# A change to a kernel

A Trainium2 kernel in raw Bass. Each change is traced through the code before it is run; then its result is given, and at the end why.

## The inputs

From the reference program:

~~~python
kernel_name = 'mk_gnn_preln_d4_gnn_r32_db1a64'
~~~

The reference program's inputs, by name, type and shape:

~~~text
x: float32 [3125, 256]
src: int32 [53125]
dst: int32 [53125]
edge_attr_3: float32 [53125, 3]
edge_type_3: int32 [53125]
edge_weight: float32 [53125]
node_type_4: int32 [3125]
L0_gnn_W: float32 [256, 256]
L0_gnn_b: float32 [256]
L0_gnn_W1: float32 [256, 256]
L0_gnn_b1: float32 [256]
L0_gnn_W2: float32 [256, 256]
L0_gnn_b2: float32 [256]
L1_gnn_W: float32 [256, 256]
L1_gnn_b: float32 [256]
L2_gnn_W_Q: float32 [3, 4, 8, 32, 32]
L2_gnn_W_K: float32 [3, 4, 8, 32, 32]
L2_gnn_W_V: float32 [3, 4, 8, 32, 32]
L2_gnn_W_E: float32 [3, 3, 8, 32, 32]
L2_gnn_mu: float32 [3, 8, 3]
L2_gnn_Wo: float32 [3, 256, 256]
L2_gnn_bo: float32 [3, 256]
L2_gnn_ln1_g: float32 [3, 256]
L2_gnn_ln1_b: float32 [3, 256]
L2_gnn_ln2_g: float32 [3, 256]
L2_gnn_ln2_b: float32 [3, 256]
L2_gnn_w1: float32 [3, 256, 1024]
L2_gnn_b1: float32 [3, 1024]
L2_gnn_w2: float32 [3, 1024, 256]
L2_gnn_b2: float32 [3, 256]
L2_gnn_out_g: float32 [256]
L2_gnn_out_b: float32 [256]
L3_gnn_W: float32 [256, 256]
L3_gnn_a_src: float32 [8, 32]
L3_gnn_a_dst: float32 [8, 32]
L3_gnn_edge_W: float32 [256, 3]
L3_gnn_edge_b: float32 [256]
L3_gnn_bias: float32 [256]
~~~

## The kernel

This version passes the check below. Parts that the changes do not touch are left out, as marked.

~~~python
import concourse.bass as bass
from concourse import mybir
from contextlib import ExitStack
F32 = mybir.dt.float32
I32 = mybir.dt.int32
U8 = mybir.dt.uint8
ALU = mybir.AluOpType
ACT = mybir.ActivationFunctionType
AX = mybir.AxisListType
P = 128
N = 3125
NB = 25
NP = NB * P
D = 256
H = 8
HD = D // H
# ... lines 17 to 25 left out
KT = 4
# ... lines 27 to 29 left out
U = 5
WT = 16
WP, WQ, WG = WT // 2, WT // 4, NT // WT
# ... lines 33 to 36 left out
SRC, DST = 0, 1
assert NPR % (2 * GP) == 0 and NB % U == 0 and T % 22 == 0 and NT % WT == 0 and NT % 4 == 0 and CH <= P
def wait(eng, sem, value):
    if isinstance(value, int) and value <= 0:
        return
    eng.wait_ge(sem, value)
    if not isinstance(value, int):
        eng.nop(nofuse=True)
def at(tensor, index):
    if isinstance(index, int):
        return tensor[:, index, :]
    return tensor[:, bass.ds(index, 1), :].rearrange("p a b -> p (a b)")
def spread(ap, axis, count):
    shape = list(ap.shape)
    shape.insert(axis, count)
    return ap.unsqueeze(axis).broadcast_to(shape)
def load_blocks(nc, engine, c, first, count):
    _, blocks = nc.values_load_multi_w_load_instructions(
        c.block_i[0:1, bass.ds(first + GP, count)], engines=[engine], min_val=0, max_val=NB - 1,
        skip_runtime_bounds_check_because="the table of blocks holds none above NB - 1")
    return blocks
class Stage:
# ... lines 59 to 70 left out
    def sb(self, name, shape, dt=F32):
        return self.stack.enter_context(self.nc.sbuf_tensor(f"{self.name}_{name}", shape, dt))
    def ps(self, name, shape, dt=F32):
        return self.stack.enter_context(self.nc.psum_tensor(f"{self.name}_{name}", shape, dt))
    def sem(self, name):
        self.sems.append(self.stack.enter_context(self.nc.semaphore(f"{self.name}_{name}")))
        return self.sems[-1]
# ... lines 78 to 81 left out
        filled, counted, made = st.sem("filled"), st.sem("counted"), st.sem("made")
        count_i, turns_i = st.sb("count_i", [P, P], I32), st.sb("turns_i", [P, NPR], I32)
        part_i, eighth_i = st.sb("part_i", [P, 1], I32), st.sb("eighth_i", [P, 1], I32)
        part, eighth, within = (st.sb(x, [P, 1]) for x in ("part", "eighth", "within"))
        split = st.sem("split")
        block = st.block()
        @block.gpsimd
        def _(pool):
            pool.memset(c.ident[:, :], 0.0).then_inc(filled, 1)
            pool.memset(c.ones[:, :], 1.0).then_inc(filled, 1)
            pool.memset(c.blank[:, :], 0.0)
            pool.iota(count_i[:, :], pattern=[[1, P]], base=0, channel_multiplier=0)
            pool.iota(turns_i[:, :], pattern=[[1, NPR]], base=0, channel_multiplier=0)
            pool.iota(part_i[:, :], pattern=[[1, 1]], base=0, channel_multiplier=1).then_inc(counted, 1)
            pool.wait_ge(filled, 2)
            pool.affine_select(out=c.ident[:, :], in_=c.ident[:, :], compare_op=ALU.not_equal, fill=1.0, base=0,
                               pattern=[[-1, P]], channel_multiplier=1)
# ... lines 99 to 120 left out
        cleared, landed, packed, counted, summed, stored = (
            st.sem(x) for x in ("cleared", "landed", "packed", "counted", "summed", "stored"))
        block = st.block()
        whole = E // T
        cut = whole // 16 * 16
# ... lines 126 to 163 left out
        def _(pe):
            pe.wait_ge(counted, NB + 1)
            pe.matmul(total[:, :], c.ones[:, :], less[:, :], start=True, stop=True).then_inc(summed, 1)
def pair_tables(st, c):
    size, size_i, nothing = st.sb("size", [P, NB]), st.sb("size_i", [P, NB], I32), st.sb("nil", [P, NB])
    offset, step = st.sb("offset", [P, NB + 1]), st.sb("step", [P, NB + 1])
    reached, stepped = st.sb("reached", [P, NPR, NB + 1]), st.sb("stepped", [P, NPR, NB + 1])
    start = st.sb("start", [P, NPR])
    done, tables_ready = st.sem("done"), st.sem("tables_ready")
    def steps(dve):
        count = [0]
        def then(instruction):
            count[0] += 1
            instruction.then_inc(done, 1)
            dve.wait_ge(done, count[0])
# ... lines 179 to 203 left out
        _, starts = nc.values_load_multi_w_load_instructions(
            c.start_i[0:1, i:i + K], engines=[mybir.EngineType.SP], min_val=0, max_val=E,
            skip_runtime_bounds_check_because="the table of starts holds none above E")
# ... lines 207 to 217 left out
        sums, turned = st.ps("sums", [NB, P]), st.ps("turned", [P, NB])
        total = st.sb("total", [NB, P])
        split, marked, hot, used, tallied, flipped = (
            st.sem(x) for x in ("split", "marked", "hot", "used", "tallied", "flipped"))
        landed, blanked = st.sem("landed"), st.sem("blanked")
        tabulate, tables_ready = pair_tables(st, c)
        block = st.block()
        @block.sync
        def _(sp):
            for k in range(KT):
                sp.dma_start(c.sum_rows[k].rearrange("(p t) f -> p (t f)", p=P), c.blank[:, :]).then_inc(blanked, 16)
            sp.wait_ge(tables_ready, 1)
            fetch_pairs(nc, sp, c, landed)
            sp.wait_ge(landed, 16 * NPR)
            sp.wait_ge(blanked, 16 * KT)
# ... lines 233 to 259 left out
        def _(pe):
            for g in range(T // C):
                wait(pe, hot, g + 1)
                for k in range(C):
                    t = g * C + k
                    last = pe.matmul(sums[:, :], highs[g % 2][:, k, :], lows[g % 2][:, k, :], start=t == 0,
                                     stop=t == T - 1)
                last.then_inc(used, 1)
            pe.wait_ge(tallied, 1)
            pe.transpose(turned[:, :], total[:, :], c.ident[0:NB, 0:NB]).then_inc(flipped, 1)
# ... lines 270 to 272 left out
        safe, rooted = st.sem("safe"), st.sem("rooted")
        full, seen = st.sb("full", [P, NB]), st.sb("seen", [P, NB])
        block = st.block()
        @block.vector
        def _(dve):
            dve.tensor_scalar(full[:, :], degree, 1.0, None, ALU.add).then_inc(safe, 1)
            dve.wait_ge(safe, 1)
            dve.memset(degree, 0.0)
            dve.tensor_scalar(seen[:, :], full[:, :], 0.0, None, ALU.is_gt)
            dve.tensor_scalar(full[:, :], full[:, :], 1e-30, None, ALU.max).then_inc(safe, 1)
            dve.wait_ge(safe, 2)
            dve.reciprocal(full[:, :], full[:, :]).then_inc(safe, 1)
            dve.wait_ge(rooted, 1)
            dve.tensor_tensor(c.dinv[:, o, :], c.dinv[:, o, :], seen[:, :], ALU.mult)
        @block.scalar
        def _(act):
            act.wait_ge(safe, 3)
            act.activation(c.dinv[:, o, :], full[:, :], ACT.Sqrt).then_inc(rooted, 1)
def load_pairs(nc, c):
    with Stage(nc, "meta") as st:
        done = st.sem("done")
# ... lines 294 to 305 left out
        flipped, keyed, placed, split, clipped_ready, filled, stored = (
            st.sem(x) for x in ("flipped", "keyed", "placed", "split", "clipped_ready", "filled", "stored"))
        block = st.block()
# ... lines 309 to 324 left out
            def then(instruction):
                count[0] += 1
                instruction.then_inc(done, 1)
                dve.wait_ge(done, count[0])
# ... lines 329 to 386 left out
        def _(act):
            for f in range(4):
                last = act.activation(fields[:, f, :, :], c.raw[:, :, :, 4 + f], ACT.Copy)
            last.then_inc(split, 1)
def normalize(nc, c, name, source, target, relu=False, gain=None, bias=None, add_to=None):
    with Stage(nc, name) as st:
        stats = st.sb("stats", [P, NB, 6])
        mean, var, gap = st.sb("mean", [P, NB]), st.sb("var", [P, NB]), st.sb("gap", [P, NB])
        scaled = [st.sb(f"scaled{s}", [P, D]) for s in range(U)]
        done, safe, rooted, counted = st.sem("done"), st.sem("safe"), st.sem("rooted"), st.sem("counted")
        centered, gained, biased, ended = (st.sem(x) for x in ("centered", "gained", "biased", "ended"))
        block = st.block()
# ... lines 399 to 401 left out
            def then(instruction):
                count[0] += 1
                instruction.then_inc(done, 1)
                dve.wait_ge(done, count[0])
# ... lines 406 to 447 left out
        def _(act):
            act.wait_ge(safe, 1)
            act.activation(gap[:, :], var[:, :], ACT.Sqrt).then_inc(rooted, 1)
# ... lines 451 to 468 left out
def linear(nc, c, name, source, weights, columns, finish, after=None):
    with Stage(nc, name) as st:
        here, here_ready = [st.sb(f"here{s}", [P, D]) for s in range(2)], st.sem("here_ready")
        turned = [st.sb(f"turned{s}", [P, 2, P]) for s in range(2)]
        flips = [st.ps(f"flips{s}", [P, 2, P]) for s in range(2)]
        product = [st.ps(f"product{s}", [P, columns]) for s in range(2)]
        flipped, turned_ready, product_ready, product_free = (
            st.sem(x) for x in ("flipped", "turned_ready", "product_ready", "product_free"))
        stored = st.sem("stored")
        block = st.block()
# ... lines 479 to 481 left out
            def flip(t, s):
                wait(pe, here_ready, t + 1)
                for k in range(2):
                    last = pe.transpose(flips[s][:, k, :], here[s][:, k * P:(k + 1) * P], c.ident[:, :])
                last.then_inc(flipped, 1)
# ... lines 487 to 515 left out
        def _(dve):
            def end(t, s):
                wait(dve, product_ready, t + 1)
                finish(dve, t, s, product[s]).then_inc(product_free, 1)
            each_block(dve, end)
        if after is not None:
            @block.sync
            def _(sp):
                sp.wait_ge(product_free, NB + 2)
                after(sp, stored)
def two_layers(nc, c, name, source, w1, b1, chunks, func, w2, finish):
    with Stage(nc, name) as st:
        here, here_ready = [st.sb(f"here{s}", [P, D]) for s in range(2)], st.sem("here_ready")
        turned = [st.sb(f"turned{s}", [P, 2, P]) for s in range(2)]
        hidden = [st.sb(f"hidden{s}", [P, chunks, P]) for s in range(2)]
        flips = st.ps("flips", [P, 2, P])
        before = [st.ps(f"before{s}", [P, chunks, P]) for s in range(2)]
        product = [st.ps(f"product{s}", [P, D]) for s in range(2)]
        flipped, turned_ready, before_ready, hidden_ready, product_ready, product_free = (
            st.sem(x) for x in ("flipped", "turned_ready", "before_ready", "hidden_ready", "product_ready",
                                "product_free"))
        block = st.block()
# ... lines 538 to 540 left out
            def flip(t, s):
                wait(pe, here_ready, t + 1)
                wait(pe, turned_ready, t + 1)
                for k in range(2):
                    last = pe.transpose(flips[:, k, :], here[s][:, k * P:(k + 1) * P], c.ident[:, :])
                last.then_inc(flipped, 1)
# ... lines 547 to 553 left out
            def down(t, s):
                wait(pe, hidden_ready, t + 1)
                wait(pe, product_free, t + 1)
                for j in range(chunks):
                    last = pe.matmul(product[s][:, :], hidden[s][:, j, :], w2[:, j, :], start=j == 0,
                                     stop=j == chunks - 1)
                last.then_inc(product_ready, 1)
# ... lines 561 to 573 left out
        def _(act):
# ... lines 575 to 577 left out
            def through(t, s):
                wait(act, before_ready, t + 1)
                for j in range(chunks):
                    last = act.activation(hidden[s][:, j, :], before[s][:, j, :], func, bias=b1[:, j:j + 1])
                last.then_inc(hidden_ready, 1)
# ... lines 583 to 590 left out
        def _(dve):
            def end(t, s):
                wait(dve, product_ready, t + 1)
                finish(dve, t, s, product[s]).then_inc(product_free, 1)
            each_block(dve, end)
def spread_sum(nc, c, name):
    ring, hots = 4, 3
    with Stage(nc, name) as st:
# ... lines 599 to 610 left out
        cleared, lowered, identical, spare, hot_ready, same_ready, repeated, moved, row_ready, counted = (
            st.sem(x) for x in ("cleared", "lowered", "identical", "spare", "hot_ready", "same_ready", "repeated",
                                "moved", "row_ready", "counted"))
        mixed_ready, taken, turned, packed, message_ready, delivered = (
# ... lines 615 to 618 left out
        block = st.block()
# ... lines 620 to 638 left out
        def _(sp):
            def load_wide(g):
                if g < WG:
                    wait(sp, repeated, (g - 1) * WQ)
                    wait(sp, same_ready, (g - 1) * WQ)
                    own = c.source_rows[g * WT:(g + 1) * WT, :].rearrange("(a t) e -> a (t e)", a=1)
# ... lines 645 to 648 left out
            for n in range(quads):
                own = slice(n * 4 * P, (n + 1) * 4 * P)
# ... lines 651 to 656 left out
            for s in range(2):
                for stored in (hot_stored, turn_stored):
                    sp.wait_ge(stored[s], 16 * (quads // 2))
        @block.vector
        def _(dve):
            def mark(n):
                wait(dve, mixed_ready, n - hots + 1)
                wait(dve, packed, n - hots + 1)
                dve.tensor_tensor(hot[n % hots][:, :, :], spread(c.count[:, :], 1, 4),
                                  spread(c.local[:, 4 * n:4 * n + 4], 2, P), ALU.is_equal).then_inc(hot_ready, 1)
# ... lines 667 to 679 left out
            def move(n):
                own = slice(4 * n, 4 * n + 4)
# ... lines 682 to 684 left out
            def place(n):
                own = slice(4 * n, 4 * n + 4)
                dve.wait_ge(moved, n + 1)
                dve.tensor_tensor(row_of[:, own], repeats[:, own], c.source[:, own], ALU.add).then_inc(row_ready, 1)
            def tally(j, b):
                dve.wait_ge(turned, j + 1)
                wait(dve, counted, j)
                to = c.degree[:, bass.ds(b, 1)]
                dve.tensor_tensor(to, to, number[:, j:j + 1], ALU.add).then_inc(counted, 1)
# ... lines 694 to 712 left out
        def _(act):
            def deliver(n):
                for i in range(2):
# ... lines 716 to 718 left out
                    act.activation(rows[n % ring][:, 2 * i:2 * i + 2, :], message[n % 2][:, 2 * i:2 * i + 2, :], ACT.Copy
                                   ).then_inc(delivered, 1)
            for n in range(quads):
                act.wait_ge(mixed_ready, n + 1)
                wait(act, message_ready, 2 * (n - 1))
                act.activation(share[n % 2][:, :, :], mixed[n % 2][:, :, 0, :], ACT.Copy).then_inc(taken, 1)
                if n >= 2:
                    act.wait_ge(turn_stored[n % 2], 16 * (n // 2))
                for i in range(2):
                    j = 2 * n + i
                    act.activation(turn8[n % 2][:, 2 * i * P:2 * (i + 1) * P].rearrange("p (u e) -> p u e", u=2),
                                   mixed[n % 2][:, 2 * i:2 * i + 2, 1, :], ACT.Copy, accum_out=number[:, j:j + 1]
                                   ).then_inc(turned, 1)
# ... lines 732 to 736 left out
                act.activation(hot8[n % 2][:, :], hot[n % hots][:, :, :].rearrange("p u n -> p (u n)"), ACT.Copy
# ... lines 738 to 740 left out
        def _(pe):
            def mix(n):
# ... lines 743 to 745 left out
                wait(pe, turned, 2 * (n - 1))
# ... lines 747 to 750 left out
            def send(n, b):
                pe.wait_ge(taken, n + 1)
                for i in range(2):
                    wait(pe, delivered, 2 * (n - 2) + i + 1)
                    for k in range(2):
                        u = 2 * i + k
                        last = pe.matmul(message[n % 2][:, u, :], share[n % 2][:, u, :], at(c.q, b[i])[:, 0:D],
                                         start=True, stop=True)
                    last.then_inc(message_ready, 1)
            pe.wait_ge(identical, 1)
            mix(0)
            for n in range(quads):
                if n % 4 == 0:
                    blocks = load_blocks(nc, mybir.EngineType.PE, c, 2 * n, 8)
# ... lines 765 to 786 stand in the diff
            def then(instruction):
# ... lines 788 to 803 stand in the diff
        rows = [st.sb(f"rows{s}", [P, 4, D]) for s in range(ring)]
        hot = [st.sb(f"hot{s}", [P, 4, P]) for s in range(hots_held)]
        sums = [st.ps(f"sums{s}", [P, 512]) for s in range(held)]
        fields = [st.sb(f"fields{s}", [4, WT, P]) for s in range(2)]
        code = [st.sb(f"code{s}", [P, 4, D]) for s in range(2)]
        code_ps = [st.ps(f"code_ps{s}", [P, 2, D]) for s in range(2)]
        landed = [st.sem(f"landed{s}") for s in range(ring)]
        hot_ready, sums_ready, added, cleared, coded, code_ready = (
            st.sem(x) for x in ("hot_ready", "sums_ready", "added", "cleared", "coded", "code_ready"))
        code_stored, fields_landed = ([st.sem(f"{x}{s}") for s in range(2)] for x in ("code_stored", "fields"))
        block = st.block()
        @block.gpsimd
        def _(pool):
            for n in range(NT // 4):
                wait(pool, sums_ready, 2 * (n - ring + 1))
                for u in range(4):
                    t = 4 * n + u
                    pool.indirect_dma_start(rows[n % ring][:, u, :], None, table,
                                            bass.IndirectOffsetOnAxis(ap=c.index[:, t:t + 1], axis=0)
# ... lines 823 to 826 left out
        def _(dve):
            def mark(n):
                wait(dve, sums_ready, 2 * (n - hots_held + 1))
                dve.tensor_tensor(hot[n % hots_held][:, :, :], spread(c.count[:, :], 1, 4),
                                  spread(c.local[:, 4 * n:4 * n + 4], 2, P), ALU.is_equal).then_inc(hot_ready, 1)
            def add(j, b):
# ... lines 833 to 837 left out
                to = at(target, b)[:, 0:D]
                dve.tensor_tensor(to, to, sums[j % held][:, 0:D], ALU.add).then_inc(added, 1)
            def shift(j):
# ... lines 841 to 843 left out
                dve.scalar_tensor_tensor(code[j // 2 % 2][:, j % 2 * 2:j % 2 * 2 + 2, :], code_ps[j % 2][:, :, :],
                                         0.0, spread(offset, 1, 2), ALU.max, ALU.add).then_inc(code_ready, 1)
# ... lines 846 to 900 left out
def fetch(nc, name, copies):
    with Stage(nc, name) as st:
        landed = st.sem("landed")
        block = st.block()
        @block.sync
        def _(sp):
            for to, source in copies:
                sp.dma_start(to, source).then_inc(landed, 16)
            sp.wait_ge(landed, 16 * len(copies))
def attend(nc, c, name, table, width, values, typed, spare=()):
    index_of = c.typed_index if typed else c.index[:, :]
    held, codes = 3, 4
    with Stage(nc, name) as st:
# ... lines 914 to 919 left out
        turned = [st.sb(f"turned{k}", [P, 4, P]) for k in range(2)]
# ... lines 921 to 928 left out
        gap, fall, diag = st.sb("gap", [H, 1]), st.sb("fall", [H, 1]), st.sb("diag", [H, H])
# ... lines 930 to 937 left out
        if not typed:
            code = [st.sb(f"code{k}", [P, 4, D]) for k in range(codes)]
            code_landed = [st.sem(f"code_landed{k}") for k in range(codes)]
            summed, joined = st.sem("summed"), st.sem("joined")
        landed = [st.sem(f"landed{s}") for s in range(ring)]
# ... lines 943 to 952 left out
        block = st.block()
# ... lines 954 to 967 left out
        def _(sp):
# ... lines 969 to 976 left out
            def load_pens(n):
                wait(sp, zz_ready, n - 1)
                wait(sp, shrink_ready, n - 2)
                own = c.mask_rows[n * WT:(n + 1) * WT, 0:4 * P]
# ... lines 981 to 998 left out
        def _(dve):
            def product(n, q):
# ... lines 1001 to 1106 left out
            for n in range(WG + 1):
                m = n - 1
                more, chain, tail = n < WG, m >= 0, m >= 1
                if chain:
                    blocks = load_blocks(nc, mybir.EngineType.DVE, c, max(m - 1, 0) * WP, 2 * WP if tail else WP)
                    before, now = blocks[0:WP], blocks[-WP:]
# ... lines 1113 to 1178 left out
        def _(act):
# ... lines 1180 to 1193 left out
            def drop(m):
                if m >= 1:
                    wait(act, gap_ready, m)
                    act.activation(fall[:, :], gap[:, :], ACT.Exp, scale=c.linked[:, m:m + 1]).then_inc(fall_ready, 1)
# ... lines 1198 to 1218 left out
        def _(pe):
            def ask(n, q, b):
                quad = n * WQ + q
                wait(pe, turned_ready, quad + 1)
# ... lines 1223 to 1251 left out
            def unflatten(m):
# ... lines 1253 to 1257 left out
                pe.transpose(below_ps, zz[:, :], c.ident[:, :]).then_inc(below_ready, 1)
# ... lines 1259 to 1289 left out
                total(m, 4)
                total(m, 5)
            for j in range(6, WP):
                total(WG - 1, j)
class Buffers:
    pass
def matrix(w):
    return w.rearrange("(k p) n -> p k n", p=P)
def row(v, n):
# ... lines 1299 to 1309 stand in the diff
            return dve.tensor_scalar(at(c.q, t)[:, 0:D], product[:, :], c.dinv[:, SRC, bass.ds(t, 1)] if not
# ... lines 1311 to 1328 stand in the diff
        block = st.block()
        @block.vector
        def _(dve):
            count = [0]
            def then(instruction):
                count[0] += 1
                instruction.then_inc(done, 1)
                dve.wait_ge(done, count[0])
            then(dve.tensor_tensor(c.h[:, :, :], c.acc[:, :, 0:D], c.q[:, :, 0:D], ALU.add))
            then(dve.tensor_tensor(c.h[:, :, :], c.h[:, :, :], spread(c.dinv[:, DST, :], 2, D), ALU.mult))
            then(dve.tensor_tensor(c.h[:, :, :], c.h[:, :, :], spread(bias[:, :], 1, NB), ALU.add))
            then(dve.tensor_scalar(c.h[:, :, :], c.h[:, :, :], 0.0, None, ALU.max))
# ... lines 1341 to 1357 stand in the diff
    types, kinds = a["L2_gnn_W_Q"].shape[1], a["L2_gnn_W_E"].shape[1]
    table = c.kv_rows.rearrange("(y n) w -> n y w", y=kinds)
    parts = 2 + kinds
    with Stage(nc, f"qkv{layer}") as st:
        weights = st.sb("weights", [P, H, parts, HD])
        with Stage(nc, f"fold{layer}") as sf:
            wk, wk_t = sf.sb("wk", [P, H, HD]), sf.sb("wk_t", [HD, H, P])
            we, scale = sf.sb("we", [HD, H, kinds, HD]), sf.sb("scale", [HD, H, kinds])
            flips, folded = sf.ps("flips", [HD, H, P]), sf.ps("folded", [P, 2, 512])
            landed, scaled, flipped, turned, folded_ready = (
                sf.sem(x) for x in ("landed", "scaled", "flipped", "turned", "folded_ready"))
# ... lines 1369 to 1371 left out
            def _(sp):
                for t in range(types):
                    r = slice(t * HD, (t + 1) * HD)
                    for to, name in ((weights[r, :, 0, :], "W_Q"), (weights[r, :, 1, :], "W_V"), (wk[r, :, :], "W_K")):
                        sp.dma_start(to, a[f"L2_gnn_{name}"][layer, t, :, :, :].rearrange("h d e -> d h e")
# ... lines 1377 to 1380 left out
                sp.dma_start(scale[:, :, :].rearrange("p h y -> p (h y)"),
# ... lines 1382 to 1385 left out
            def _(pe):
                pe.wait_ge(landed, 16 * copies)
                for h in range(H):
                    last = pe.transpose(flips[:, h, :], wk[:, h, :], c.ident[:, :])
                last.then_inc(flipped, 1)
                pe.wait_ge(turned, 1)
# ... lines 1392 to 1397 left out
            def _(dve):
                dve.wait_ge(landed, 16 * copies)
                dve.tensor_scalar(scale[:, :, :], scale[:, :, :], float(HD) ** -0.5, None, ALU.mult).then_inc(scaled, 1)
                dve.wait_ge(scaled, 1)
                dve.tensor_tensor(we[:, :, :, :], we[:, :, :, :], spread(scale[:, :, :], 3, HD), ALU.mult
                                  ).then_inc(scaled, 1)
                dve.wait_ge(flipped, 1)
                for k in range(2):
                    last = dve.tensor_copy(wk_t[:, 4 * k:4 * k + 4, :], flips[:, 4 * k:4 * k + 4, :])
                last.then_inc(turned, 1)
# ... lines 1408 to 1412 left out
        turned = [st.sb(f"turned{s}", [P, H, P]) for s in range(2)]
        key_rows = [st.sb(f"key_rows{s}", [P, kinds, D]) for s in range(2)]
        value_rows = [st.sb(f"value_rows{s}", [P, D]) for s in range(2)]
        flips = st.ps("flips", [P, H, P])
        product = [st.ps(f"product{s}", [P, 3, 512]) for s in range(2)]
        here_ready, flipped, turned_ready, product_ready, rows_ready, values_ready, kept = (
            st.sem(x) for x in ("here_ready", "flipped", "turned_ready", "product_ready", "rows_ready",
                                "values_ready", "kept"))
        stored = [st.sem(f"stored{s}") for s in range(2)]
        puts = 1 + kinds
        block = st.block()
# ... lines 1424 to 1442 left out
        def _(dve):
            def part(t, s):
                wait(dve, flipped, t - 1)
# ... lines 1446 to 1450 left out
            def end(t, s, i):
                wait(dve, product_ready, t + 1)
                wait(dve, stored[s], i * (16 * puts))
                for to, source in (pieces(s, 0, at(c.q, t)[:, 0:D].rearrange("p (h e) -> p h e", h=H)) +
                                   pieces(s, 1, value_rows[s][:, :].rearrange("p (h e) -> p h e", h=H))):
                    last = dve.tensor_copy(to, source)
                last.then_inc(values_ready, 1)
# ... lines 1458 to 1463 left out
        def _(act):
# ... lines 1465 to 1470 left out
            def end(t, s, i):
                wait(act, values_ready, t + 1)
                wait(act, stored[s], i * (16 * puts))
                for y in range(kinds):
                    for to, source in pieces(s, 2 + y, key_rows[s][:, y, :].rearrange("p (h e) -> p h e", h=H)):
                        last = act.activation(to, source, ACT.Copy)
                last.then_inc(rows_ready, 1)
            lagged(act, turn, end)
        @block.tensor
        def _(pe):
            def flip(t, s):
                wait(pe, here_ready, t + 1)
                wait(pe, turned_ready, t)
                for h in range(H):
                    last = pe.transpose(flips[:, h, :], here[s][:, h, :, :].rearrange("p y d -> p (y d)"),
                                        c.ident[:, :])
                last.then_inc(flipped, 1)
# ... lines 1488 to 1511 left out
def divide(nc, c, name, floor, finish):
    with Stage(nc, name) as st:
        total = st.sb("total", [P, NB * H])
        done = st.sem("done")
        block = st.block()
# ... lines 1517 to 1519 left out
            def then(instruction):
                count[0] += 1
                instruction.then_inc(done, 1)
                dve.wait_ge(done, count[0])
# ... lines 1524 to 1529 left out
def dense(nc, c, a, l, mask, follow):
    CN = NB // U
    kinds, types = a["L2_gnn_W_E"].shape[1], a["L2_gnn_W_Q"].shape[1]
    parts = 2 + kinds
    OUT, MLP, KEYS = range(3)
    steps = [(OUT, t) for t in range(2 * U)]
# ... lines 1536 to 1544 left out
    drawn = {}
    for i, (kind, t) in enumerate(steps):
# ... lines 1547 to 1552 left out
    with Stage(nc, f"L2d{l}") as st:
        wo, w1, w2 = st.sb("wo", [P, 2, D]), st.sb("w1", [P, 2, 4 * D]), st.sb("w2", [P, 8, D])
        b1, rows = st.sb("b1", [P, 8]), st.sb("rows", [P, 6, D])
        total = st.sb("total", [P, NB * H])
        turned = [st.sb(f"turned{s}", [P, 4, P]) for s in range(3)]
        hidden = [st.sb(f"hidden{s}", [P, 8, P]) for s in range(2)]
        stats = st.sb("stats", [P, 2 * U, 6])
        mean, var, gap = (st.sb(x, [P, 2 * U]) for x in ("mean", "var", "gap"))
        scaled, part = st.sb("scaled", [P, U, D]), st.sb("part", [P, 2, D])
        flips = [st.ps(f"flips{s}", [P, 4, P]) for s in range(2)]
        before = [st.ps(f"before{s}", [P, 4, P]) for s in range(2)]
        product = [st.ps(f"product{s}", [P, 512]) for s in range(2)]
        draft = [st.ps(f"draft{s}", [P, 512]) for s in range(2)]
        done, divided, moved, flipped, turned_ready, product_ready, product_free, before_ready, hidden_ready = (
            st.sem(x) for x in ("done", "divided", "moved", "flipped", "turned_ready", "product_ready",
                                "product_free", "before_ready", "hidden_ready"))
        mid, safe, rooted, centered, gained, first_ready, second_ready = (
            st.sem(x) for x in ("mid", "safe", "rooted", "centered", "gained", "first_ready", "second_ready"))
# ... lines 1571 to 1588 left out
        block = st.block()
        chunk_of_nodes = c.kept_rows.rearrange("(b p) d -> p b d", p=P)
        def own(g):
            return slice(g * U, (g + 1) * U)
# ... lines 1593 to 1636 left out
            def then(instruction):
                count[0] += 1
                instruction.then_inc(done, 1)
                dve.wait_ge(done, count[0])
# ... lines 1641 to 1807 left out
            def root(g):
                lo, hi = (0 if g + 1 < CN else U), (2 * U if g >= 1 else U)
                act.wait_ge(safe, g + 2)
                act.activation(gap[:, lo:hi], var[:, lo:hi], ACT.Sqrt).then_inc(rooted, 1)
# ... lines 1812 to 1876 left out
            def down(t):
                p = drawn[(MLP, t)]
                pe.wait_ge(hidden_ready, 2 * t + 2)
                wait(pe, product_free, p - 1)
                for j in range(8):
                    last = pe.matmul(product[p % 2][:, 0:D], hidden[t % 2][:, j, :], w2[:, j, :], start=j == 0,
                                     stop=j == 7)
                last.then_inc(product_ready, 1)
# ... lines 1885 to 1911 left out
        kind_i, kind = st.sb("kind_i", [P, NB], I32), st.sb("kind", [P, NB])
        cleared, landed, made = st.sem("cleared"), st.sem("landed"), st.sem("made")
        block = st.block()
        full = N // P * P
        @block.sync
        def _(sp):
            sp.wait_ge(cleared, 1)
            sp.dma_start(kind_i[:, 0:NB - 1], a["node_type_4"]).then_inc(landed, 16)
            sp.dma_start(kind_i[0:N - full, NB - 1:NB], a["node_type_4_rest"]).then_inc(landed, 16)
        @block.vector
        def _(dve):
            dve.memset(kind_i[:, :], 0).then_inc(cleared, 1)
            dve.wait_ge(landed, 32)
            dve.tensor_copy(kind[:, :], kind_i[:, :]).then_inc(made, 1)
            dve.wait_ge(made, 1)
            for y in range(mask.shape[1]):
                dve.tensor_scalar(mask[:, y, :], kind[:, :], float(y), None, ALU.is_equal)
# ... lines 1929 to 1931 left out
        block = st.block()
        @block.sync
        def _(sp):
            chip, dram = c.x[:, :, :], c.parked.rearrange("(b p) d -> p b d", p=P)
            sp.dma_start(*((chip, dram) if back else (dram, chip))).then_inc(moved, 16)
            sp.wait_ge(moved, 16)
# ... lines 1938 to 1958 left out
        part, mid = st.sb("part", [P, 2, D]), st.sem("mid")
# ... lines 1960 to 1963 left out
        def end(dve, t, s, product):
            dve.tensor_copy(at(c.h, t), product[:, :])
            dve.tensor_tensor(part[:, s, :], product[:, :], ends[:, :], ALU.mult).then_inc(mid, 1)
            wait(dve, mid, t + 1)
            return dve.tensor_reduce(at(top, t), part[:, s, :].rearrange("p (h d) -> p h d", h=H), AX.X, ALU.add)
# ... lines 1969 to 1977 left out
        bias = st.sb("bias", [P, D])
# ... lines 1979 to 1984 left out
def program(nc, a, out):
    c = Buffers()
    with ExitStack() as ctx:
        def sb(name, shape, dt=F32):
            return ctx.enter_context(nc.sbuf_tensor(name, shape, dt))
        c.ident, c.count = sb("ident", [P, P]), sb("count", [P, P])
        c.x = sb("x", [P, NB, D])
        c.dinv = sb("dinv", [P, 2, NB])
        c.degree, c.spare_row = sb("degree", [P, NB]), sb("spare_row", [P, 1])
# ... lines 1994 to 2000 left out
        c.source_rows = nc.dram_tensor("source_rows", [NT, P], F32, kind="Internal").ap()
        c.sum_rows = [nc.dram_tensor(f"sum_rows{k}", [NP + P, D], F32, kind="Internal").ap() for k in range(KT)]
        c.kv_rows = nc.dram_tensor("kv_rows", [3 * NP, 2 * D], F32, kind="Internal").ap()
        c.feature_rows = nc.dram_tensor("feature_rows", [NP, D + H], F32, kind="Internal").ap()
        c.parked = nc.dram_tensor("parked", [NP, D], F32, kind="Internal").ap()
        c.rows256 = nc.dram_tensor("rows256", [NP, D], F32, kind="Internal").ap()
        c.kept_rows = nc.dram_tensor("kept_rows", [NP, D], F32, kind="Internal").ap()
        c.mask_rows = nc.dram_tensor("mask_rows", [NT, 5 * P], F32, kind="Internal").ap()
# ... lines 2009 to 2012 left out
        with ExitStack() as prep:
            def psb(name, shape, dt=F32):
                return prep.enter_context(nc.sbuf_tensor(name, shape, dt))
            c.ones, c.blank = psb("ones", [P, P]), psb("blank", [P, (NP + P) // P * D])
            c.block, c.raw = psb("block", [P, NPR]), psb("raw", [CH, 2, PAIR, EF])
# ... lines 2018 to 2024 left out
        c.hold, c.acc = sb("hold", [P, NB * D]), sb("acc", [P, NB, VC])[:, :, :]
# ... lines 2026 to 2035 left out
        cleared, landed = st.sem("cleared"), st.sem("landed")
        block = st.block()
        @block.vector
        def _(dve):
            dve.memset(c.x[:, NB - 1, :], 0.0).then_inc(cleared, 1)
        @block.sync
        def _(sp):
            full = N // P * P
            sp.dma_start(c.x[:, 0:NB - 1, :], x[0:full, :].rearrange("(b p) d -> p b d", p=P)).then_inc(landed, 16)
            sp.wait_ge(cleared, 1)
            sp.dma_start(c.x[0:N - full, NB - 1, :], x[full:N, :]).then_inc(landed, 16)
            sp.wait_ge(landed, 32)
def store_nodes(nc, c, out):
    with Stage(nc, "store") as st:
        stored = st.sem("stored")
        block = st.block()
        @block.sync
        def _(sp):
            full = N // P * P
            sp.dma_start(out[0:full, :].rearrange("(b p) d -> p b d", p=P), c.x[:, 0:NB - 1, :]).then_inc(stored, 16)
            sp.dma_start(out[full:N, :], c.x[0:N - full, NB - 1, :]).then_inc(stored, 16)
            sp.wait_ge(stored, 32)
# ... lines 2058 to 2082 left out
~~~

## The check

Each version is built for the chip and then run in the instruction-level simulator with its race detector on. The run must end, and the outputs must be finite and agree with the reference within bounds. A version can fail by a data race, a semaphore race, a deadlock, NaN or inf, wrong values, a read of memory that it has not written, or a refusal by the build. The simulator fills memory that was never written with NaN and refuses most reads of bytes that still belong to an earlier tile. The race detector takes semaphore waits and drains, with what follows from them, as order. Queue order serves between TensorE's matmuls and transposes, except in the row-tile case below; on another engine it does not order a compute instruction's write after an earlier compute instruction's read, whatever the distance. It also counts as data races, when nothing orders them, two engines on one PSUM bank and 32-partition quadrant, reads included; two matmuls from different row tiles of one tiling mode into one bank and quadrant; and two Pool instructions in which different Q7 cores both read or both write the same 16 partitions, the cores being counted from each operand's start partition. A wait on an engine's compute instruction covers its earlier compute instructions. Most reads of SBUF or PSUM bytes last written under another tensor's name are refused, padding included.

## Change 1, to the kernel above

~~~diff
--- before.py
+++ after.py
@@ -765,22 +765,62 @@
                 if n + 1 < quads:
                     mix(n + 1)
                 send(n, blocks[2 * n % 8:2 * n % 8 + 2])
-def total_tables(nc, c, name, bias):
+def between_sums(nc, c, name, bias, w1, b1, w2, b2, w):
+    CN = NB // U
+    UP, NEXT = range(2)
+    steps = [(UP, t) for t in range(2 * U)]
+    for t in range(NB):
+        steps.append((NEXT, t))
+        if t + 2 * U < NB:
+            steps.append((UP, t + 2 * U))
+    drawn = {}
+    for i, step in enumerate(steps):
+        if step[0] == NEXT:
+            drawn[step] = len(drawn)
+        if i and steps[i - 1][0] == UP:
+            drawn[steps[i - 1]] = len(drawn)
     with Stage(nc, name) as st:
         others = [st.sb(f"other{k}", [P, NB, D])[:, :, :] for k in range(2)]
         parts = [c.h, c.acc[:, :, 0:D]] + others
-        landed = [st.sem(f"landed{g}") for g in range(NB // U)]
-        done = st.sem("done")
+        turned = [st.sb(f"turned{s}", [P, 2, P]) for s in range(3)]
+        hidden = [st.sb(f"hidden{s}", [P, 2, P]) for s in range(2)]
+        full, seen = st.sb("full", [P, NB]), st.sb("seen", [P, NB])
+        stats = st.sb("stats", [P, U, 6])
+        mean, var, gap, shift = (st.sb(x, [P, U]) for x in ("mean", "var", "gap", "shift"))
+        part = st.sb("part", [P, 2, D])
+        flips = [st.ps(f"flips{s}", [P, 512]) for s in range(2)]
+        before = [st.ps(f"before{s}", [P, 512]) for s in range(2)]
+        product = [st.ps(f"product{s}", [P, 512]) for s in range(2)]
+        landed = [st.sem(f"landed{g}") for g in range(CN)]
+        done, paired, summed, flipped, turned_ready, before_ready, hidden_ready, product_ready, product_free = (
+            st.sem(x) for x in ("done", "paired", "summed", "flipped", "turned_ready", "before_ready", "hidden_ready",
+                                "product_ready", "product_free"))
+        mid, safe, rooted, shifted, normed, counted, count_rooted, stored = (
+            st.sem(x) for x in ("mid", "safe", "rooted", "shifted", "normed", "counted", "count_rooted", "stored"))
         block = st.block()
+        table = c.rows256.rearrange("(b p) d -> p b d", p=P)
+        def own(g):
+            return slice(g * U, (g + 1) * U)
         @block.sync
         def _(sp):
-            for g in range(NB // U):
+            for g in range(CN):
                 for k in range(KT):
-                    sp.dma_start(parts[k][:, g * U:(g + 1) * U, :],
+                    sp.dma_start(parts[k][:, own(g), :],
                                  c.sum_rows[k][g * U * P:(g + 1) * U * P, :].rearrange("(b p) d -> p b d", p=P)
                                  ).then_inc(landed[g], 16)
-            for g in range(NB // U):
-                sp.wait_ge(landed[g], 16 * KT)
+            for g in range(CN):
+                sp.wait_ge(product_free, drawn[(NEXT, own(g).stop - 1)] + 1)
+                sp.dma_start(table[:, own(g), :], c.q[:, own(g), 0:D]).then_inc(stored, 16)
+            sp.wait_ge(stored, 16 * CN)
+        @block.gpsimd
+        def _(pool):
+            for g in range(CN):
+                pool.wait_ge(landed[g], 16 * KT)
+                pool.tensor_tensor(others[0][:, own(g), :], others[0][:, own(g), :], others[1][:, own(g), :], ALU.add
+                                   ).then_inc(paired, 1)
+                pool.wait_ge(paired, 2 * g + 1)
+                pool.tensor_tensor(others[0][:, own(g), :], others[0][:, own(g), :], c.q[:, own(g), 0:D], ALU.add
+                                   ).then_inc(paired, 1)
         @block.vector
         def _(dve):
             count = [0]
@@ -788,16 +828,151 @@
                 count[0] += 1
                 instruction.then_inc(done, 1)
                 dve.wait_ge(done, count[0])
-            for g in range(NB // U):
-                own = slice(g * U, (g + 1) * U)
-                to, one, two, three = (x[:, own, :] for x in parts)
+            def count_edges():
+                then(dve.tensor_scalar(full[:, :], c.degree[:, :], 1.0, None, ALU.add))
+                dve.tensor_scalar(seen[:, :], full[:, :], 0.0, None, ALU.is_gt)
+                then(dve.tensor_scalar(full[:, :], full[:, :], 1e-30, None, ALU.max))
+                dve.reciprocal(full[:, :], full[:, :]).then_inc(counted, 1)
+            def add_tables(g):
                 dve.wait_ge(landed[g], 16 * KT)
-                dve.tensor_tensor(two, two, three, ALU.add)
-                then(dve.tensor_tensor(to, to, one, ALU.add))
-                then(dve.tensor_tensor(two, two, c.q[:, own, 0:D], ALU.add))
-                then(dve.tensor_tensor(to, to, two, ALU.add))
-                then(dve.tensor_tensor(to, to, spread(c.dinv[:, SRC, own], 2, D), ALU.mult))
-                then(dve.tensor_tensor(to, to, spread(bias[:, :], 1, U), ALU.add))
+                then(dve.tensor_tensor(c.h[:, own(g), :], c.h[:, own(g), :], c.acc[:, own(g), 0:D], ALU.add))
+                dve.wait_ge(paired, 2 * g + 2)
+                then(dve.tensor_tensor(c.h[:, own(g), :], c.h[:, own(g), :], others[0][:, own(g), :], ALU.add))
+                for t in range(g * U, (g + 1) * U):
+                    dve.scalar_tensor_tensor(c.h[:, t, :], c.h[:, t, :], c.dinv[:, SRC, t:t + 1], bias, ALU.mult, ALU.add
+                                             ).then_inc(summed, 1)
+            def add_up(t):
+                i = drawn[(UP, t)]
+                dve.wait_ge(product_ready, i + 1)
+                dve.tensor_tensor(part[:, t % 2, :], product[i % 2][:, 0:D], b2, ALU.add).then_inc(mid, 1)
+                dve.wait_ge(mid, t + 1)
+                dve.tensor_tensor(c.x[:, t, :], c.x[:, t, :], part[:, t % 2, :], ALU.add).then_inc(product_free, 1)
+            def measure(g):
+                dve.wait_ge(product_free, drawn[(UP, own(g).stop - 1)] + 1)
+                for k in range(U):
+                    last = dve.bn_stats(stats[:, k, :], c.x[:, g * U + k, :])
+                then(last)
+                wait(dve, normed, g * U)
+                then(dve.tensor_tensor(mean[:, :], stats[:, :, 1], stats[:, :, 4], ALU.add))
+                then(dve.tensor_tensor(gap[:, :], stats[:, :, 1], stats[:, :, 4], ALU.subtract))
+                then(dve.tensor_scalar(mean[:, :], mean[:, :], -0.5, None, ALU.mult))
+                then(dve.tensor_tensor(gap[:, :], gap[:, :], gap[:, :], ALU.mult))
+                then(dve.tensor_tensor(var[:, :], stats[:, :, 2], stats[:, :, 5], ALU.add))
+                then(dve.tensor_scalar(var[:, :], var[:, :], 1.0 / D, 1e-5, ALU.mult, ALU.add))
+                then(dve.scalar_tensor_tensor(var[:, :], gap[:, :], 0.25, var[:, :], ALU.mult, ALU.add))
+                dve.reciprocal(var[:, :], var[:, :]).then_inc(safe, 1)
+            def shift_mean(g):
+                dve.wait_ge(rooted, g + 1)
+                dve.tensor_tensor(shift[:, :], mean[:, :], gap[:, :], ALU.mult).then_inc(shifted, 1)
+            def scale_next(t):
+                i = drawn[(NEXT, t)]
+                dve.wait_ge(product_ready, i + 1)
+                dve.tensor_scalar(c.q[:, t, 0:D], product[i % 2][:, 0:D], c.dinv[:, DST, t:t + 1], None, ALU.mult
+                                  ).then_inc(product_free, 1)
+            count_edges()
+            add_tables(0)
+            add_tables(1)
+            for t in range(U):
+                add_up(t)
+            measure(0)
+            for t in range(U, 2 * U - 1):
+                if t == U + 1:
+                    shift_mean(0)
+                if t == U + 2:
+                    add_tables(2)
+                add_up(t)
+            dve.wait_ge(count_rooted, 1)
+            then(dve.tensor_tensor(c.dinv[:, DST, :], c.dinv[:, DST, :], seen[:, :], ALU.mult))
+            for t in range(NB):
+                g, s = t // U, t % U
+                scale_next(t)
+                if t + 2 * U - 1 < NB:
+                    add_up(t + 2 * U - 1)
+                if s == 0 and g + 1 < CN:
+                    measure(g + 1)
+                if s == 2 and g + 1 < CN:
+                    shift_mean(g + 1)
+                if s == 3 and g + 3 < CN:
+                    add_tables(g + 3)
+        @block.scalar
+        def _(act):
+            def drain(i):
+                act.wait_ge(flipped, i + 1)
+                if i >= 3:
+                    kind, t = steps[i - 3]
+                    if kind == UP:
+                        act.wait_ge(before_ready, t + 1)
+                    if kind == NEXT:
+                        act.wait_ge(product_ready, drawn[(NEXT, t)] + 1)
+                act.activation(turned[i % 3][:, :, :], flips[i % 2][:, 0:2 * P].rearrange("p (k e) -> p k e", k=2), ACT.Copy
+                               ).then_inc(turned_ready, 1)
+            def through(t):
+                act.wait_ge(before_ready, t + 1)
+                if t >= 2:
+                    act.wait_ge(product_ready, drawn[(UP, t - 2)] + 1)
+                for j in range(2):
+                    last = act.activation(hidden[t % 2][:, j, :], before[t % 2][:, j * P:(j + 1) * P], ACT.Relu,
+                                          bias=b1[:, j:j + 1])
+                last.then_inc(hidden_ready, 1)
+            def root(g):
+                act.wait_ge(safe, g + 1)
+                act.activation(gap[:, :], var[:, :], ACT.Sqrt).then_inc(rooted, 1)
+                act.wait_ge(shifted, g + 1)
+                for k in range(U):
+                    act.activation(c.h[:, g * U + k, :], c.x[:, g * U + k, :], ACT.Relu, bias=shift[:, k:k + 1],
+                                   scale=gap[:, k:k + 1]).then_inc(normed, 1)
+            act.wait_ge(counted, 1)
+            act.activation(c.dinv[:, DST, :], full[:, :], ACT.Sqrt).then_inc(count_rooted, 1)
+            drain(0)
+            for i, (kind, t) in enumerate(steps):
+                if i + 1 < len(steps):
+                    drain(i + 1)
+                if kind == UP:
+                    through(t)
+                    if t == U + 1:
+                        root(0)
+                if kind == NEXT and t % U == 1 and t // U + 1 < CN:
+                    root(t // U + 1)
+        @block.tensor
+        def _(pe):
+            def flip(i):
+                kind, t = steps[i]
+                wait(pe, turned_ready, i - 1)
+                pe.wait_ge(summed if kind == UP else normed, t + 1)
+                for k in range(2):
+                    last = pe.transpose(flips[i % 2][:, k * P:(k + 1) * P], c.h[:, t, k * P:(k + 1) * P], c.ident[:, :])
+                last.then_inc(flipped, 1)
+            def work(i):
+                kind, t = steps[i]
+                pe.wait_ge(turned_ready, i + 1)
+                if kind == UP:
+                    wait(pe, hidden_ready, t - 1)
+                    for j in range(2):
+                        for k in range(2):
+                            last = pe.matmul(before[t % 2][:, j * P:(j + 1) * P], w1[:, k, j * P:(j + 1) * P],
+                                             turned[i % 3][:, k, :], start=k == 0, stop=k == 1)
+                    last.then_inc(before_ready, 1)
+                if kind == NEXT:
+                    p = drawn[(NEXT, t)]
+                    wait(pe, product_free, p - 1)
+                    for k in range(2):
+                        last = pe.matmul(product[p % 2][:, 0:D], turned[i % 3][:, k, :], w[:, k, :], start=k == 0,
+                                         stop=k == 1)
+                    last.then_inc(product_ready, 1)
+            def down(t):
+                p = drawn[(UP, t)]
+                pe.wait_ge(hidden_ready, t + 1)
+                wait(pe, product_free, p - 1)
+                for j in range(2):
+                    last = pe.matmul(product[p % 2][:, 0:D], hidden[t % 2][:, j, :], w2[:, j, :], start=j == 0, stop=j == 1)
+                last.then_inc(product_ready, 1)
+            flip(0)
+            for i, (kind, t) in enumerate(steps):
+                if i + 1 < len(steps):
+                    flip(i + 1)
+                work(i)
+                if i and steps[i - 1][0] == UP:
+                    down(steps[i - 1][1])
 def gather_sum(nc, c, name, table, target, encode, offset):
     ring, hots_held, held = 8, 3, 3
     with Stage(nc, name) as st:
@@ -1299,11 +1474,12 @@
     return v.rearrange("(a n) -> a n", a=1)[:, :].broadcast_to([P, n])
 def layer0(nc, c, a):
     with Stage(nc, "L0") as st:
-        w, w1, w2 = (st.sb(x, [P, 2, D]) for x in ("w", "w1", "w2"))
+        w, w1, w2, next_w = (st.sb(x, [P, 2, D]) for x in ("w", "w1", "w2", "next_w"))
         b, b2 = st.sb("b", [P, D]), st.sb("b2", [P, D])
         b1 = st.sb("b1", [P, 2])
         fetch(nc, "L0w", [(w[:, :, :], matrix(a["L0_gnn_W"])), (w1[:, :, :], matrix(a["L0_gnn_W1"])),
-                          (w2[:, :, :], matrix(a["L0_gnn_W2"])), (b[:, :], row(a["L0_gnn_b"], D)),
+                          (w2[:, :, :], matrix(a["L0_gnn_W2"])), (next_w[:, :, :], matrix(a["L1_gnn_W"])),
+                          (b[:, :], row(a["L0_gnn_b"], D)),
                           (b2[:, :], row(a["L0_gnn_b2"], D)), (b1[:, :], a["L0_gnn_b1"])])
         normalize(nc, c, "L0n", c.x, c.h, relu=True)
         def scale(dve, t, s, product):
@@ -1311,18 +1487,7 @@
                                      isinstance(t, int) else c.dinv[:, SRC, t:t + 1], None, ALU.mult)
         linear(nc, c, "L0p", c.h, w, D, scale)
         spread_sum(nc, c, "L0s")
-        total_tables(nc, c, "L0d", b)
-        inverse_root(nc, c, "L0r", c.degree[:, :], DST)
-        with Stage(nc, "L0o") as so:
-            part, mid = so.sb("part", [P, 2, D]), so.sem("mid")
-            def end(dve, t, s, product):
-                dve.tensor_tensor(part[:, s, :], product[:, :], b2[:, :], ALU.add).then_inc(mid, 1)
-                wait(dve, mid, t + 1)
-                return dve.tensor_tensor(at(c.x, t), at(c.x, t), part[:, s, :], ALU.add)
-            two_layers(nc, c, "L0m", c.h, w1, b1, 2, ACT.Relu, w2, end)
-def store_table(sp, stored, c):
-    sp.dma_start(c.rows256.rearrange("(b p) d -> p b d", p=P), c.q[:, :, 0:D]).then_inc(stored, 16)
-    sp.wait_ge(stored, 16)
+        between_sums(nc, c, "L0m", b[:, :], w1, b1, w2, b2[:, :], next_w)
 def degree_scale(nc, c, name, bias):
     with Stage(nc, name) as st:
         done = st.sem("done")
@@ -1341,17 +1506,12 @@
             then(dve.tensor_tensor(c.x[:, :, :], c.x[:, :, :], c.h[:, :, :], ALU.add))
 def layer1(nc, c, a):
     with Stage(nc, "L1") as st:
-        w, b = st.sb("w", [P, 2, D]), st.sb("b", [P, D])
+        b = st.sb("b", [P, D])
         encode, offset = st.sb("encode", [4, D]), st.sb("offset", [P, D])
-        fetch(nc, "L1w", [(w[:, :, :], matrix(a["L1_gnn_W"])), (b[:, :], row(a["L1_gnn_b"], D)),
+        fetch(nc, "L1w", [(b[:, :], row(a["L1_gnn_b"], D)),
                           (encode[0:3, :], a["L3_gnn_edge_W"]),
                           (encode[3:4, :], a["L3_gnn_edge_b"].rearrange("(a n) -> a n", a=1)),
                           (offset[:, :], row(a["L3_gnn_a_dst"].rearrange("h d -> (h d)"), D))])
-        normalize(nc, c, "L1n", c.x, c.h, relu=True)
-        def scale(dve, t, s, product):
-            return dve.tensor_scalar(at(c.q, t)[:, 0:D], product[:, :], c.dinv[:, DST, bass.ds(t, 1)] if not
-                                     isinstance(t, int) else c.dinv[:, DST, t:t + 1], None, ALU.mult)
-        linear(nc, c, "L1p", c.h, w, D, scale, after=lambda sp, stored: store_table(sp, stored, c))
         gather_sum(nc, c, "L1s", c.rows256, c.acc, encode[:, :], offset[:, :])
         degree_scale(nc, c, "L1d", b)
 def queries_keys_values(nc, c, a, layer, mask):
~~~

### Trace

1. Hunks in order.
- `total_tables` becomes `between_sums`. It adds tensors `turned` x3, `hidden` x2, `full`, `seen`, `stats`, `mean/var/gap/shift`, `part`; six one-bank PSUM tensors; 17 named semaphores plus 5 `landed`; and programs on sync, gpsimd, vector, scalar and tensor.
- `layer0` adds `next_w`, fetches `L1_gnn_W`, and replaces three stages with one call.
- `store_table` is removed. `layer1` loses `w`, `normalize` and `linear`.

2. Schedule `steps`: UP0..UP9, then for t=0..24 NEXT t and (t+10<25) UP t+10. So indices 0-9 are UP0-9, 10 NEXT0, 11 UP10, 12 NEXT1, 13 UP11, ..., 38 NEXT14, 39 UP24, 40 NEXT15 ... 49 NEXT24. Numbering of `drawn`: at i the NEXT comes first, then the previous UP. i=1 gives UP0=0, ..., i=9 UP8=8; i=10 NEXT0=9, UP9=10; i=11 has previous NEXT, nothing; i=12 NEXT1=11, UP10=12; ... i=38 NEXT14=37, UP23=38; i=40 NEXT15=39, UP24=40; NEXT16=41 ... NEXT24=49. PE order: `work(i)` then `down` of the previous UP: the same order.

3. DVE release order against `drawn`: before the loop `add_up` 0..8 (draws 0-8); then t=0: `scale_next(0)` 9, `add_up(9)` 10; t=1: 11, 12. At t=15, 39 and `add_up(24)` 40. Counts of `product_free` therefore match draws. PE waits `product_free >= p-1` before draw p, freeing draw p-2 in the same slot p%2. That closes slot reuse.

4. PE/ACT pipeline. PE: flip(0); for i: flip(i+1), work(i), down(previous UP). ACT: drain(0); for i: drain(i+1), then through(t) for UP. flip(i+1) needs `turned_ready >= i`, meaning drain(i-1), which read `flips[(i+1)%2]`. Closed.
drain(i) writes `turned[i%3]`, last read by work(i-3). For UP it waits `before_ready >= t+1`, for NEXT `product_ready >= drawn+1`. Closed.
work(UP t) writes `before[t%2]` after `hidden_ready >= t-1`, meaning through(t-2) complete. `through(t)` writes `hidden[t%2]` after `product_ready >= drawn[UP t-2]+1`. Closed.
Bank groups: in `before`, j=0's group closes before j=1's starts in the same bank; j=1's start clears bits only, data stays. Fine.

5. Does `b1`, `w1` have the right form? `w1[:, k, ...]` is a tensor sliced; `bias=b1[:, j:j+1]` likewise. `b2[:, :]` and `b[:, :]` are passed as APs and used directly. `add_up` reads one PSUM input and one SBUF. Legal. `before` holds hidden^T with partition = hidden feature, as a per-partition bias requires.

6. Deadlock through DVE order. add_up(t) needs down(t), i.e. work(t+1) before it on PE. For `add_up(8)`: down(8) follows work(9), which needs flip(10) issued first on PE, since at i=9 PE runs flip(10) before work(9). flip(10) is NEXT0 and needs `normed >= 1`. At i=9 PE order: flip(10), work(9), down(8). So add_up(8) waits for normed>=1, from root(0). root(0) sits on ACT after through(6): it needs `safe>=1` (measure(0), after add_up(0..4)) and `shifted>=1`: shift_mean(0) at t==6, before add_up(6). through(6) on ACT comes after drain(7): flip(7) needs `summed >= 8`, covered by add_tables(0,1) = 10. through(6) needs draw of UP4 complete: down(4) at PE i=5. down(4) waits `product_free >= 3`. Available. through(6) needs work(6): PE i=6 after flip(7), work(6) waits `turned_ready>=7`; down(5) waits hidden 6. So root(0) is reached, measure(0) needs add_up(4): down(4) reachable. shift_mean(0) precedes add_up(6) in DVE after add_up(5): down(5) at i=6 needs `hidden_ready>=6`. Reachable. Then root(0) issues `normed` 1..5. DVE meanwhile runs add_tables(2), needing `paired` only. Fine.

7. flip(11)=UP10 needs `summed>=11`: add_tables(2) at t==7, before add_up(7). PE flip(11) is at i=10. Fine. Does ACT starve? After root(0), ACT i=7: drain(8), through(7), and so on; drain(10) at i=9 before through(9). flip(10) follows root(0). Fine.
add_up(8) then `count_rooted`, produced at ACT start by `counted`. DVE loop t=0: scale_next(0) draw 9: work(10), after flip(11). add_up(9): down(9) at i=10 after work(10). measure(1): needs product_free draw of UP9 = 11; the DVE has just done it. `wait normed >= 5`: done. t=1: scale_next(1) draw 11 is work(12), after flip(13)=UP11 (summed 15 holds) and flip(12)=NEXT1 (normed 2). add_up(10). t=2: scale_next(2) is work(14): flip(15)=UP12. Then shift_mean(1) waits rooted>=2. root(1) on ACT runs after NEXT with t%5==1: t=1, index 12, after drain(13). Reachable; safe>=2 from measure(1) at t=0. root(1) waits `shifted>=2`, issued at DVE after scale_next(2), add_up(11). Does scale_next(2) need ACT beyond root(1)? ACT blocked at i=12 after drain(13). scale_next(2) is work(14), needing `turned_ready>=15`, drain(14). drain(14) on ACT is at i=13, after root(1). root(1) waits `shifted >= 2`, which DVE increments only after `scale_next(2)`, which waits for `product_ready >= drawn[NEXT2]+1 = 14`.

8. Check that cycle with exact order. DVE t=2: `scale_next(t)` first, then `add_up(11)`, then `if s == 2 ... shift_mean(g+1)`. ACT at i=12, kind NEXT t=1: `drain(13)`, then `t % U == 1 and t // U + 1 < CN` is 1 and 1<5, so `root(1)`: `safe>=2` passes, Sqrt raises `rooted` to 2, then `act.wait_ge(shifted, 2)`. Index check: NEXT0=10, UP10=11, NEXT1=12, UP11=13, NEXT2=14. Draws: NEXT2=13 (i=14), after UP10=12. product_ready 14 needs work(14) on PE: `pe.wait_ge(turned_ready, 15)`, which is drain(0..14). ACT has issued drains 0..13 only, so `turned_ready` is 14. ACT cannot issue drain(14) until `shifted` reaches 2.

9. Could `shifted` reach 2 any other way? Its only increment is in `shift_mean`; calls are shift_mean(0) at pre-loop t==6 and shift_mean(g+1) at s==2. At t=0 and t=1 nothing else calls it. DVE executes in order, so scale_next(2) blocks it. ACT's queue is also in order; `drain` is issued only by scalar. The printed hunk carries the whole program of all engines, so nothing is hidden.

10. Recheck for root(0), where no such cycle arose: shift_mean(0) came before add_up(6) and after add_up(5). add_up(5) needs down(5) at PE i=6, requiring hidden(5) (ACT i=5) and work(6), turned_ready>=7, drain(6) at ACT i=5; flip(7) needs turned_ready>=6. ACT waits in root(0) after through(6) at i=6. No cycle there. So the first blocked round is group 1.

11. Other places, briefly. Reciprocal then Sqrt gives 1/std, with `mean` negated: sum of halves times -0.5, and variance from 0.25·gap². Values sound. `normed` guards `gap` rewriting, and `mean` too through `shifted`. The Pool's reads of `c.q[:, own(g)]` precede scale_next's writes through `paired` and `add_tables`. PSUM use is six banks. None of these fails before the cycle.

12. Weighing. The riskiest finding is the three-way wait: ACT root(1) on `shifted`, DVE shift_mean(1) behind scale_next(2) on `product_ready`, PE work(14) on `turned_ready` 15, ACT drain(14) behind root(1). It involves only semaphores and in-order queues, so it holds on every schedule. No earlier race was found in the lines that run before it. The forecast is that the run stops with vector, scalar and tensor waiting for one another.

Verdict before the run: it deadlocks (chance of passing: 4 in 100).

### Result

The version deadlocked.

~~~text
DeadlockException: Deadlock detected!
simulate(): machine quiescent with 18 timeline(s) still parked — deadlock:
  core 0 I-15528: parked on SemWait { wait: SyncWait { sync_type: semaphore, id: 186, ant_name: Some("L0m_product_free"), wait_mode: sem_ge_imm, wait_value: Some(18), wait_reg: None }, receive_overhead_ns: 0 }
  core 0 I-15700: parked on SemWait { wait: SyncWait { sync_type: semaphore, id: 185, ant_name: Some("L0m_product_ready"), wait_mode: sem_ge_imm, wait_value: Some(14), wait_reg: None }, receive_overhead_ns: 7 }
  core 0 I-15996: parked on SemWait { wait: SyncWait { sync_type: semaphore, id: 190, ant_name: Some("L0m_shifted"), wait_mode: sem_ge_imm, wait_value: Some(2), wait_reg: None }, receive_overhead_ns: 8 }
[cut]
~~~

## Trying a fix

Step 8 found this: the printed waits `L0m_product_ready` 14 and `L0m_shifted` 2 are its `scale_next(2)` and `root(1)`; `L0m_product_free` 18 is sync behind NEXT4. The listing is cut. `shift_mean(g + 1)` must precede `scale_next(2)`, keeping ACT's order; every later group shares the line.

~~~diff
--- before.py
+++ after.py
@@ -891,5 +891,5 @@
                 if s == 0 and g + 1 < CN:
                     measure(g + 1)
-                if s == 2 and g + 1 < CN:
+                if s == 1 and g + 1 < CN:
                     shift_mean(g + 1)
                 if s == 3 and g + 3 < CN:
~~~

At t=1 the vector engine needs only work(12) and down(10), fed by drain(12) and through(10), both queued before root(1). Then `rooted` 2 frees shift_mean(1), and `shifted` 2 frees root(1). Groups 2 to 4 repeat this; t=16 has no `add_up` and needs only drain(41). No count changes. What remains is a fault hidden behind the deadlock, such as `degree` no longer being cleared where a left-out line relies on it; that seems unlikely. Chance of passing: 88 in 100.

The patched version passed the check.

The run confirms that the cycle is gone and that the outputs agree with the reference within bounds, so leaving `degree` uncleared does them no harm in this run; it was not run on a chip. The patch cures the fault, with no wait added. The vector engine now stops for `rooted` before `scale_next(5g+2)` and `add_up(5g+11)`, no longer after them. The lines show no other place to mend; the pre-loop `shift_mean(0)` was already placed right.

## Why change 1 failed

Each engine's waits stand in its own program order, so an engine may stop in mid-stream only for an increment that needs nothing it issues later. That rule comes from the code. Before the change, `normalize` and `linear` were separate stages, so the waits of the normalization and these matmuls were not interleaved.

The Trainium skill's PSUM page calls the ScalarE and VectorE queues strict FIFO, and its hang page lists unsatisfiable semaphore waits, so a chip would hang too; not run.

The trace in hindsight. The forecast was right, and by the real cause. Step 7 reached the cycle and step 8 decided it; step 9 closed the other ways in which `shifted` could rise.

Recounted, these hold: draws of 9 for NEXT0, 13 for NEXT2 and 49 for NEXT24; 17 named semaphores; `flip(13)` needing 12 of the 15 `summed`; step 10's reason why `root(0)` does not block, as `shift_mean(0)` precedes `add_up(6)`. Step 1 counts `done`, the five `landed` and the sync and vector programs as added, though `total_tables` had them, and step 6's "needing `paired` only" leaves out the wait on `landed[g]` in `add_tables`. Neither touches the verdict.

No deciding step rested on left-out lines. The first result agrees that nothing failed earlier, which step 11 closed briefly, and the patched version bears out that step's values in the simulator.

To carry over. When a new software pipeline makes one engine wait in mid-stream for another, write out what each engine has already issued at that wait, and check that the awaited increment does not stand behind an instruction that needs, directly or through other engines, anything that the waiting engine issues only after that wait. Test the first group inside the steady loop separately from the group handled before it.
